# A change to a kernel

A Trainium2 kernel in raw Bass. Each change is traced through the code before it is run; then its result is given, and at the end why.

## The inputs

From the reference program:

~~~python
kernel_name = 'mk_adaln_attn_ffn_d1_seqx_r2_7b9f08'
~~~

The reference program's inputs, by name, type and shape:

~~~text
x: float32 [64, 128, 512]
cond_1024: float32 [64, 512]
L0_cond_W_z: float32 [512, 512]
L0_cond_U_z: float32 [512, 512]
L0_cond_C_z: float32 [512, 512]
L0_cond_b_z: float32 [512]
L0_cond_W_r: float32 [512, 512]
L0_cond_U_r: float32 [512, 512]
L0_cond_C_r: float32 [512, 512]
L0_cond_b_r: float32 [512]
L0_cond_W: float32 [512, 512]
L0_cond_U: float32 [512, 512]
L0_cond_C: float32 [512, 512]
L0_cond_b: float32 [512]
L0_attn_W: float32 [512, 512]
L0_attn_bias: float32 [512]
L0_cond2_weight: float32 [512, 512]
L0_ffn_W_r: float32 [512, 512]
L0_ffn_W_k: float32 [512, 512]
L0_ffn_W_v: float32 [512, 512]
L0_ffn_mu_r: float32 [512]
L0_ffn_mu_k: float32 [512]
~~~

## The kernel

This version passes the check below. Parts that the changes do not touch are left out, as marked.

~~~python
from contextlib import ExitStack
import numpy as np
import concourse.bass as bass
from concourse import mybir
F32 = mybir.dt.float32
F32R = mybir.dt.float32r
F16 = mybir.dt.float16
U32 = mybir.dt.uint32
ALU = mybir.AluOpType
ACT = mybir.ActivationFunctionType
AX_X = mybir.AxisListType.X
RMAX = bass.bass_isa.ReduceOp.max
P = 128
B, T, D = 64, 128, 512
KT = D // P
STEPS = 4
WINDOWS = T // STEPS
N = STEPS * B
HALF = KT // 2
STATE_SCALE = 2.0 ** 14
WEIGHT_TOP = 2.0 ** 14
TINY = 2.0 ** -90
EXPONENT = 0x7F800000
PASSES = ((0, 0), (0, 1), (1, 0))
EPS = 1e-08
YS_SCALE = float(np.float32(1.0) / np.sqrt(np.float32(D)))
W16 = ["attn", "u_r", "u_z", "u_h"]
W32 = ["cond", "key", "gate", "value", "w_r", "w_z", "w_h"]
WC = ["c_r", "c_z", "c_h"]
SLOT_OF = {"w_r": 0, "u_r": 1, "c_r": 2, "w_z": 3, "u_z": 2, "c_z": 0, "w_h": 1, "u_h": 3, "c_h": 0,
           "attn": 2, "cond": 3, "cond_sq": 4, "key": 2, "gate": 3, "value": 2}
SPLIT_ORDER = ["w_r", "u_r", "w_z", "u_z", "w_h", "u_h", "attn", "cond", "key", "gate", "value"]
MAX_ORDER = [n for n in SPLIT_ORDER if n in W16]
B_R, B_Z, B_H, MU_R, MU_K = range(5)
NVEC = 5
PRODUCTS = ["attn", "hproj", "cond", "key", "gate", "value", "rproj", "zproj"]
def gru_ffn_kernel(nc, x, weights, small, bias_row, out):
    ctx = ExitStack()
    with ctx:
        def sb(name, shape, dt=F32):
            return ctx.enter_context(nc.sbuf_tensor(name, shape, dt))
        def sem(name):
            return ctx.enter_context(nc.semaphore(name))
        def psum(name, shape):
            return ctx.enter_context(nc.psum_tensor(name, shape, F32))
        wt = {n: sb("w_" + n, [P, 2, KT, D], F32R) for n in W32}
        wt |= {n: sb("w_" + n, [P, 2, KT, D], F16) for n in W16}
        x_parts = sb("x_parts", [P, 2, KT, N], F32R)
        with nc.sbuf_tensor("stage_ab", [P, 2, KT, D], F32) as stage_ab:
            pass
        a_parts = sb("a_parts", [P, 2, KT, N], F32R)
# ... lines 52 to 54 left out
        YW = (STEPS + 1) * B
        scratch = sb("scratch", [P, 5 * KT * N + KT * YW])
        bufs = scratch[:, 0:5 * KT * N].rearrange("p (i k n) -> p i k n", i=5, k=KT)
        rproj, zproj, hproj, x2, raw = (bufs[:, i] for i in range(5))
        yy = scratch[:, 5 * KT * N:5 * KT * N + KT * YW].rearrange("p (k n) -> p k n", k=KT)
        y_now = yy[:, :, B:YW]
        y_shift = yy[:, :, 0:N]
        def rows(first):
            return scratch[:, first * KT * N:first * KT * N + KT * D].rearrange("p (k m) -> p k m", k=KT)
        slots = [rows(0), rows(2), stage_ab[:, 0], stage_ab[:, 1], rows(3)]
# ... lines 65 to 68 left out
        rg, zg, hc, state = (work[:, i * KT * B:(i + 1) * KT * B].rearrange("p (k b) -> p k b", k=KT)
                             for i in range(4))
        bias_in, bias_sum = work[0:1, 0:D], work[0:1, D:2 * D]
        cond_v = {n: sb("v_" + n, [P, KT, B]) for n in WC}
        ys = sb("ys", [P, KT, B])
        demod = sb("demod", [P, KT, B])
        vec = sb("vec", [P, NVEC, KT])
        rest = sb("rest", [P, NVEC, KT])
        attn_bias = sb("attn_bias", [P, KT])
        wmax = sb("wmax", [P, len(W16)])
        wtop = sb("wtop", [P, len(W16)])
        wpow = sb("wpow", [P, len(W16)])
        wrec = sb("wrec", [P, len(W16)])
        wscale = sb("wscale", [P, len(W16)])
        unscale = sb("unscale", [P, len(W16)])
        zero = sb("zero", [P, 1])
        one = sb("one", [P, 1])
        ps_r, ps_z, ps_c = (psum("ps_" + n, [P, 2, KT, B])[:, 0] for n in "rzc")
        ps_even = [psum(f"ps_even{h}", [P, HALF, N]) for h in range(2)]
        ps_odd = [psum(f"ps_odd{h}", [P, HALF, N]) for h in range(2)]
        small_in = sem("small_in")
        stage_in = [sem(f"stage_in{i}") for i in range(max(SLOT_OF.values()))]
        consts_done, bias_done, bias_acc, bias_col = sem("consts_done"), sem("bias_done"), sem("bias_acc"), sem("bias_col")
        cgate_acc, cgate_taken = sem("cgate_acc"), sem("cgate_taken")
        scan_done, sq_done, demod_acc, demod_done = sem("scan_done"), sem("sq_done"), sem("demod_acc"), sem("demod_done")
        ysq_done, root_done = sem("ysq_done"), sem("root_done")
        max_done, top_done, pow_done, scale_done = sem("max_done"), sem("top_done"), sem("pow_done"), sem("scale_done")
        w_hi, w_lo = sem("w_hi"), sem("w_lo")
        cleared = sem("cleared")
        r_acc, z_acc, c_acc = sem("r_acc"), sem("z_acc"), sem("c_acc")
        acc = {n: sem(n + "_acc") for n in PRODUCTS}
        taken = {n: sem(n + "_taken") for n in PRODUCTS}
        r_pre, z_pre, c_pre = sem("r_pre"), sem("z_pre"), sem("c_pre")
        r_sig, z_sig, c_tanh = sem("r_sig"), sem("z_sig"), sem("c_tanh")
        rh_full, rh_hi, rh_ready = sem("rh_full"), sem("rh_hi"), sem("rh_ready")
        diff_done, zdiff_done, state_done = sem("diff_done"), sem("zdiff_done"), sem("state_done")
        h_hi, h_ready = sem("h_hi"), sem("h_ready")
        x_hi, x_ready = sem("x_hi"), sem("x_ready")
        x2_done, xs_done, xs_hi, xs_ready = sem("x2_done"), sem("xs_done"), sem("xs_hi"), sem("xs_ready")
        prev_k_tile, mix_k, xk_hi, xk_ready = sem("prev_k_tile"), sem("mix_k"), sem("xk_hi"), sem("xk_ready")
        prev_r_tile, mix_r, xr_hi, xr_ready = sem("prev_r_tile"), sem("mix_r"), sem("xr_hi"), sem("xr_ready")
        y_kept = sem("y_kept")
# ... lines 111 to 114 left out
        out_stored = [sem(f"out_stored{h}") for h in range(2)]
        def wait(eng, semaphore, value):
            if not isinstance(value, int) or value > 0:
                eng.wait_ge(semaphore, value)
        def halves(g, h):
            return 2 * g + h + 1
        def half(buf, h):
            return buf[:, HALF * h:HALF * h + HALF]
        def over_time(a):
            k = a.shape[1]
            return a.unsqueeze(2).broadcast_to([P, k, STEPS, B])
        def by_time(a):
            return a.rearrange("p k (t b) -> p k t b", t=STEPS)
        def at_step(a, s):
            return a[:, :, s * B:(s + 1) * B]
        def occupants(name):
            names = list(SLOT_OF)
            return [n for n in names[:names.index(name)] if SLOT_OF[n] == SLOT_OF[name]]
        def staged(eng, name):
            eng.wait_ge(stage_in[SLOT_OF[name]], 16 * (len(occupants(name)) + 1))
            return slots[SLOT_OF[name]]
        def used_up(eng, name):
            if name in WC:
                eng.wait_ge(cgate_acc, WC.index(name) + 1)
            elif name == "cond_sq":
                eng.wait_ge(demod_acc, 1)
            else:
                eng.wait_ge(w_lo, SPLIT_ORDER.index(name) + 1)
        def weights_split(eng, name):
            eng.wait_ge(w_hi, SPLIT_ORDER.index(name) + 1)
            eng.wait_ge(w_lo, SPLIT_ORDER.index(name) + 1)
        block = ctx.enter_context(nc.Block())
        @block.sync
        def _(sp):
            def load_raw(g):
                for h in range(2):
                    sp.dma_start(half(raw, h), x[g][:, HALF * h:HALF * h + HALF]).then_inc(raw_in[h], 16)
            def load_res(g):
                for h in range(2):
                    wait(sp, out_stored[h], 16 * g)
                    sp.dma_start(half(x2, h), x[g][:, HALF * h:HALF * h + HALF]).then_inc(res_in[h], 16)
            sp.dma_start(vec[:, :, :], small[:, 0:NVEC * KT]).then_inc(small_in, 16)
            sp.dma_start(ys[:, :, :], small[:, NVEC * KT:NVEC * KT + KT * B]).then_inc(small_in, 16)
            sp.dma_start(bias_in, bias_row).then_inc(small_in, 16)
            load_raw(0)
            for name in weights:
                if name == "value":
                    used_up(sp, "cond_sq")
                    load_res(0)
                    load_raw(1)
                if occupants(name):
                    used_up(sp, occupants(name)[-1])
                sp.dma_start(slots[SLOT_OF[name]], weights[name]).then_inc(stage_in[SLOT_OF[name]], 16)
            def window(g, gru=True, proj=True):
                if proj:
                    sp.wait_ge(kact_ready, halves(g - 1, 1))
                    load_raw(g + 1)
                for h in range(2):
                    sp.wait_ge(out_ready, halves(g - 1, h))
                    sp.dma_start(out[g - 1][:, HALF * h:HALF * h + HALF], half(x2, h)).then_inc(out_stored[h], 16)
                if gru:
                    load_res(g)
            with sp.Fori(1, WINDOWS - 1) as g:
                window(g)
            window(WINDOWS - 1, proj=False)
            window(WINDOWS, gru=False, proj=False)
            for h in range(2):
                sp.wait_ge(out_stored[h], 16 * WINDOWS)
        @block.tensor
        def _(pe):
            def tile_product(ps_tile, w, data, m, ks, first, last, **group):
                for k in ks:
                    for i, (wp, dp) in enumerate(PASSES):
                        mm = pe.matmul(ps_tile, w[:, wp, k, m * P:(m + 1) * P], data(dp, k),
                                       start=first and k == ks[0] and i == 0,
                                       stop=last and k == ks[-1] and i == len(PASSES) - 1, **group)
                return mm
            def step_product(ps, w, data, done):
                for m in range(KT):
                    mm = tile_product(ps[:, m], wt[w], data, m, range(KT), True, True)
                mm.then_inc(done, 1)
            def reset_update(g, s):
                wait(pe, h_ready, STEPS * g + s)
                step_product(ps_r, "u_r", lambda dp, k: hist[:, dp, k, (s - 1) % STEPS], r_acc)
                step_product(ps_z, "u_z", lambda dp, k: hist[:, dp, k, (s - 1) % STEPS], z_acc)
            def candidate(g, s):
                pe.wait_ge(rh_ready, STEPS * g + s + 1)
                step_product(ps_c, "u_h", lambda dp, k: rh_parts[:, dp, k], c_acc)
            def by_rows(name, ps, w, data, m):
                mm = tile_product(ps[m // HALF][:, m % HALF], wt[w], data, m, range(KT), True, True)
                if m % HALF == HALF - 1:
                    mm.then_inc(acc[name], 1)
            def by_cols(name, ps, w, data, k):
                for m in range(KT):
                    mm = tile_product(ps[m // HALF][:, m % HALF], wt[w], data, m, [k],
                                      k == 0 and m % HALF == 0, k == KT - 1, skip_group_check=True)
                    if k == KT - 1 and m % HALF == HALF - 1:
                        mm.then_inc(acc[name], 1)
            def parts(buf):
                return lambda dp, k: buf[:, dp, k]
            def attn(g, ms, gru=True):
                for m in ms:
                    if m % HALF == 0:
                        if gru:
                            pe.wait_ge(taken["rproj"], halves(g, m // HALF))
                        else:
                            pe.wait_ge(taken["gate"], halves(g - 2, m // HALF))
                            wait(pe, h_ready, STEPS * g)
                    by_rows("attn", ps_even, "attn", lambda dp, k: hist[:, dp, k].rearrange("p t b -> p (t b)"), m)
            def hidden_proj(g, ms):
                for m in ms:
                    if m % HALF == 0:
                        wait(pe, taken["zproj"], halves(g, m // HALF))
                    by_rows("hproj", ps_odd, "w_h", parts(x_parts), m)
            def cond(g, ms):
                for m in ms:
                    if m == 0:
                        pe.wait_ge(xs_ready, halves(g - 1, 1))
                    if m % HALF == 0:
                        pe.wait_ge(taken["attn"], halves(g - 1, m // HALF))
                    by_rows("cond", ps_even, "cond", parts(a_parts), m)
            def key(g, ks, gru=True):
                for k in ks:
                    if k == 0:
                        if gru:
                            pe.wait_ge(taken["hproj"], halves(g, 1))
                        else:
                            pe.wait_ge(taken["value"], halves(g - 2, 1))
                    if k % HALF == 0:
                        pe.wait_ge(xk_ready, halves(g - 1, k // HALF))
                    by_cols("key", ps_odd, "key", parts(b_parts), k)
            def gate(g, ks):
                for k in ks:
                    if k == 0:
                        pe.wait_ge(taken["cond"], halves(g - 1, 1))
                    if k % HALF == 0:
                        pe.wait_ge(xr_ready, halves(g - 1, k // HALF))
                    by_cols("gate", ps_even, "gate", parts(x_parts), k)
            def value(g, ks):
                for k in ks:
                    if k == 0:
                        weights_split(pe, "value")
                        pe.wait_ge(taken["key"], halves(g - 1, 1))
                    if k % HALF == 0:
                        pe.wait_ge(kact_ready, halves(g - 1, k // HALF))
                    by_cols("value", ps_odd, "value", parts(a_parts), k)
            def reset_proj(g, ms, tail=True):
                for m in ms:
                    if m == 0:
                        pe.wait_ge(x_ready, halves(g + 1, 1))
                    if m % HALF == 0 and tail:
                        pe.wait_ge(taken["gate"], halves(g - 1, m // HALF))
                    if m % HALF == 0 and not tail:
                        wait(pe, taken["rproj"], halves(g, m // HALF))
                    by_rows("rproj", ps_even, "w_r", parts(x_parts), m)
            def update_proj(g, ms, tail=True):
                for m in ms:
                    if m % HALF == 0 and tail:
                        pe.wait_ge(taken["value"], halves(g - 1, m // HALF))
                    if m % HALF == 0 and not tail:
                        wait(pe, taken["hproj"], halves(g, m // HALF))
                    by_rows("zproj", ps_odd, "w_z", parts(x_parts), m)
            def window(g, gru=True, tail=True, proj=True):
                every = range(KT)
                if gru:
                    reset_update(g, 0)
                if tail:
                    attn(g, every, gru)
                if gru:
                    hidden_proj(g, every)
                    candidate(g, 0)
                if tail:
                    cond(g, every)
                if gru:
                    reset_update(g, 1)
                if tail:
                    key(g, range(0, 3), gru)
                if gru:
                    candidate(g, 1)
                if tail:
                    key(g, range(3, 4), gru)
                    gate(g, range(0, 2))
                if gru:
                    reset_update(g, 2)
                if tail:
                    gate(g, range(2, 4))
                    value(g, range(0, 1))
                if gru:
                    candidate(g, 2)
                if tail:
                    value(g, range(1, 4))
                if gru:
                    reset_update(g, 3)
                if proj:
                    reset_proj(g, every, tail)
                if gru:
                    candidate(g, 3)
                if proj:
                    update_proj(g, every, tail)
            def condition(name, ps):
                w = staged(pe, name)
                for m in range(KT):
                    for k in range(KT):
                        mm = pe.matmul(ps[:, m], w[:, k, m * P:(m + 1) * P], ys[:, k], start=k == 0, stop=k == KT - 1)
                mm.then_inc(cgate_acc, 1)
            pe.wait_ge(consts_done, 3)
            pe.wait_ge(bias_done, 1)
            for m in range(KT):
                mm = pe.matmul(ps_odd[1][:, 0, m:m + 1], bias_sum[:, m * P:(m + 1) * P], one[0:1, :],
                               start=True, stop=True)
            mm.then_inc(bias_acc, 1)
            pe.wait_ge(small_in, 48)
            pe.wait_ge(x_ready, halves(0, 1))
            weights_split(pe, "w_r")
            for m in range(KT):
                by_rows("rproj", ps_even, "w_r", parts(x_parts), m)
            condition("c_r", ps_r)
            weights_split(pe, "w_z")
            pe.wait_ge(bias_col, 1)
            for m in range(KT):
                by_rows("zproj", ps_odd, "w_z", parts(x_parts), m)
            condition("c_z", ps_z)
            condition("c_h", ps_c)
            pe.wait_ge(cgate_taken, len(WC))
            pe.wait_ge(cleared, 2)
            weights_split(pe, "u_h")
            reset_update(0, 0)
            hidden_proj(0, range(KT))
            candidate(0, 0)
            reset_update(0, 1)
            candidate(0, 1)
            reset_update(0, 2)
            candidate(0, 2)
            pe.wait_ge(taken["rproj"], halves(0, 0))
            pe.wait_ge(sq_done, 1)
            pe.wait_ge(ysq_done, 2)
            w = slots[SLOT_OF["cond_sq"]]
            for m in range(KT):
                for k in range(KT):
                    mm = pe.matmul(ps_even[0][:, 0, m * B:(m + 1) * B], w[:, k, m * P:(m + 1) * P], ysq[:, k],
                                   start=k == 0, stop=k == KT - 1)
            mm.then_inc(demod_acc, 1)
            reset_update(0, 3)
            pe.wait_ge(demod_done, 1)
# ... lines 359 to 367 left out
        def _(act):
            def sigmoid(buf, pre, done, n):
                act.wait_ge(pre, n)
                act.activation(buf, buf, ACT.Sigmoid).then_inc(done, 1)
            def gates(g, s):
                n = STEPS * g + s + 1
                sigmoid(rg, r_pre, r_sig, n)
                sigmoid(zg, z_pre, z_sig, n)
            def tanh(g, s):
                n = STEPS * g + s + 1
                act.wait_ge(c_pre, n)
                act.activation(hc, hc, ACT.Tanh).then_inc(c_tanh, 1)
            def take_attn(q, h):
                if h == 0:
                    wait(act, out_ready, halves(q - 1, 1))
                act.wait_ge(acc["attn"], halves(q, h))
                for m in range(HALF):
                    a = act.activation(y_now[:, HALF * h + m], ps_even[h][:, m], ACT.Identity,
                                       bias=attn_bias[:, HALF * h + m:HALF * h + m + 1],
                                       scale=unscale[:, W16.index("attn"):W16.index("attn") + 1])
                a.then_inc(taken["attn"], 1)
            def split_hi(dst, src, ready, done, q, h):
                act.wait_ge(ready, halves(q, h))
                act.copy(half(dst[:, 0], h), half(src, h)).then_inc(done, 1)
            def prev(q, h, mu, done, last_reader):
                wait(act, last_reader, halves(q, h))
                if last_reader is x_ready:
                    act.wait_ge(taken["cond"], halves(q, h))
                for m in range(HALF * h, HALF * h + HALF):
                    act.mul(raw[:, m], y_shift[:, m], rest[:, mu, m:m + 1]).then_inc(done, 1)
            def keep_last(q):
                act.wait_ge(prev_r_tile, KT * (q + 1))
                act.copy(yy[:, :, 0:B], yy[:, :, N:YW]).then_inc(y_kept, 1)
            def relu(q, h):
                act.wait_ge(acc["key"], halves(q, h))
                act.wait_ge(xr_ready, halves(q, h))
                act.activation(half(raw, h), ps_odd[h][:, :, :], ACT.Relu).then_inc(taken["key"], 1)
            def take_gate(q, h):
                act.wait_ge(y_kept, q + 1)
                act.wait_ge(acc["gate"], halves(q, h))
                act.activation(half(y_now, h), ps_even[h][:, :, :], ACT.Sigmoid).then_inc(taken["gate"], 1)
            def split_x(g, h, tail=True):
                act.wait_ge(raw_in[h], 16 * (g + 1))
                if tail:
                    act.wait_ge(acc["gate"], halves(g - 2, 1))
                elif g > 0:
                    act.wait_ge(acc["hproj"], halves(g - 1, 1))
                act.copy(half(x_parts[:, 0], h), half(raw, h)).then_inc(x_hi, 1)
            def window(g, gru=True, tail=True, proj=True):
                q = g - 1
                if gru:
                    gates(g, 0)
                if tail:
                    take_attn(q, 0)
                    take_attn(q, 1)
                    split_hi(a_parts, y_now, xs_done, xs_hi, q, 0)
                    split_hi(a_parts, y_now, xs_done, xs_hi, q, 1)
                if gru:
                    tanh(g, 0)
                if tail:
                    prev(q, 0, MU_K, prev_k_tile, x_ready)
                    split_hi(b_parts, raw, mix_k, xk_hi, q, 0)
                    prev(q, 1, MU_K, prev_k_tile, x_ready)
                if gru:
                    sigmoid(rg, r_pre, r_sig, STEPS * g + 2)
                if tail:
                    split_hi(b_parts, raw, mix_k, xk_hi, q, 1)
                    prev(q, 0, MU_R, prev_r_tile, xk_ready)
                if gru:
                    sigmoid(zg, z_pre, z_sig, STEPS * g + 2)
                if tail:
                    split_hi(x_parts, raw, mix_r, xr_hi, q, 0)
                    prev(q, 1, MU_R, prev_r_tile, xk_ready)
                if gru:
                    tanh(g, 1)
                if tail:
                    split_hi(x_parts, raw, mix_r, xr_hi, q, 1)
                    keep_last(q)
                    relu(q, 0)
                    relu(q, 1)
                    split_hi(a_parts, raw, relu_sq, kact_hi, q, 0)
                    split_hi(a_parts, raw, relu_sq, kact_hi, q, 1)
                if gru:
                    gates(g, 2)
                if tail:
                    take_gate(q, 0)
                    take_gate(q, 1)
                if gru:
                    tanh(g, 2)
                if proj:
                    split_x(g + 1, 0, tail)
                    split_x(g + 1, 1, tail)
                if gru:
                    gates(g, 3)
                    tanh(g, 3)
            def split_weight(name):
                w = staged(act, name)
                if name in W16:
                    i = W16.index(name)
                    act.wait_ge(scale_done, 2 * MAX_ORDER.index(name) + 1)
                    act.mul(wt[name][:, 0], w, wscale[:, i:i + 1]).then_inc(w_hi, 1)
                else:
                    act.copy(wt[name][:, 0], w).then_inc(w_hi, 1)
            def condition(name, ps, b):
                act.wait_ge(cgate_acc, WC.index(name) + 1)
                for m in range(KT):
                    a = act.activation(cond_v[name][:, m], ps[:, m], ACT.Identity, bias=vec[:, b, m:m + 1])
                a.then_inc(cgate_taken, 1)
            split_x(0, 0, tail=False)
            split_x(0, 1, tail=False)
            act.wait_ge(small_in, 48)
            act.wait_ge(bias_acc, 1)
            act.copy(attn_bias[:, :], ps_odd[1][:, 0, 0:KT]).then_inc(bias_col, 1)
            split_weight("w_r")
            split_weight("u_r")
            split_weight("w_z")
            condition("c_r", ps_r, B_R)
            split_weight("u_z")
            split_weight("w_h")
            condition("c_z", ps_z, B_Z)
            split_weight("u_h")
            condition("c_h", ps_c, B_H)
            gates(0, 0)
            tanh(0, 0)
            gates(0, 1)
            tanh(0, 1)
            gates(0, 2)
            split_weight("attn")
            tanh(0, 2)
            split_weight("cond")
            act.wait_ge(demod_done, 1)
            act.activation(droot, dvar, ACT.Sqrt).then_inc(root_done, 1)
            split_weight("key")
            split_x(1, 0, tail=False)
            split_x(1, 1, tail=False)
            gates(0, 3)
            split_weight("gate")
            tanh(0, 3)
            split_weight("value")
            with act.Fori(1, WINDOWS - 1) as g:
                window(g)
            window(WINDOWS - 1, proj=False)
            window(WINDOWS, gru=False, proj=False)
        @block.gpsimd
        def _(pool):
            for n, name in enumerate(MAX_ORDER):
                i = W16.index(name)
                pool.wait_ge(max_done, n + 1)
                pool.partition_all_reduce(wtop[:, i:i + 1], wmax[:, i:i + 1], P, RMAX).then_inc(top_done, 1)
            def square(q, h):
                pool.wait_ge(taken["key"], halves(q, h))
                pool.tensor_tensor(half(raw, h), half(raw, h), half(raw, h), ALU.mult).then_inc(relu_sq, 1)
            def residual(q, h):
                pool.wait_ge(taken["value"], halves(q, h))
                pool.tensor_tensor(half(x2, h), half(x2, h), half(y_now, h), ALU.add).then_inc(out_ready, 1)
            def window(g):
                for stage_of in (square, residual):
                    for h in range(2):
                        stage_of(g - 1, h)
            with pool.Fori(1, WINDOWS + 1) as g:
                window(g)
        @block.vector
        def _(dve):
            def add_projection(dst, ps, w, name, proj, g, s, acc_sem, done):
                if s == 0:
                    dve.wait_ge(taken[name], halves(g, 1))
                dve.wait_ge(acc_sem, STEPS * g + s + 1)
                i = W16.index(w)
                dve.scalar_tensor_tensor(dst, ps, unscale[:, i:i + 1], at_step(proj, s), ALU.mult, ALU.add).then_inc(done, 1)
            def reset_pre(g, s):
                add_projection(rg, ps_r, "u_r", "rproj", rproj, g, s, r_acc, r_pre)
            def reset_mul(g, s):
                dve.wait_ge(r_sig, STEPS * g + s + 1)
                dve.tensor_tensor(rg, rg, state, ALU.mult).then_inc(rh_full, 1)
            def reset_split(g, s):
                n = STEPS * g + s + 1
                dve.wait_ge(rh_full, n)
                dve.tensor_copy(rh_parts[:, 0], rg).then_inc(rh_hi, 1)
                dve.wait_ge(rh_hi, n)
                dve.tensor_tensor(rh_parts[:, 1], rg, rh_parts[:, 0], ALU.subtract).then_inc(rh_ready, 1)
            def reset(g, s):
                reset_pre(g, s)
                reset_mul(g, s)
                reset_split(g, s)
            def update(g, s):
                add_projection(zg, ps_z, "u_z", "zproj", zproj, g, s, z_acc, z_pre)
            def candidate_pre(g, s):
                add_projection(hc, ps_c, "u_h", "hproj", hproj, g, s, c_acc, c_pre)
            def blend(g, s):
                n = STEPS * g + s + 1
                dve.wait_ge(c_tanh, n)
                dve.scalar_tensor_tensor(hc, hc, STATE_SCALE, state, ALU.mult, ALU.subtract).then_inc(diff_done, 1)
                dve.wait_ge(diff_done, n)
                dve.wait_ge(z_sig, n)
                dve.tensor_tensor(hc, hc, zg, ALU.mult).then_inc(zdiff_done, 1)
                dve.wait_ge(zdiff_done, n)
                dve.tensor_tensor(state, state, hc, ALU.add).then_inc(state_done, 1)
                dve.wait_ge(state_done, n)
                dve.tensor_copy(hist[:, 0, :, s], state).then_inc(h_hi, 1)
                dve.wait_ge(h_hi, n)
                dve.tensor_tensor(hist[:, 1, :, s], state, hist[:, 0, :, s], ALU.subtract).then_inc(h_ready, 1)
            def new_state(g, s):
                candidate_pre(g, s)
                blend(g, s)
            def take_proj(name, g, h, dst, ps, v):
                dve.wait_ge(acc[name], halves(g, h))
                dve.tensor_tensor(by_time(half(dst, h)), by_time(ps[h]), over_time(half(cond_v[v], h)), ALU.add)\
                    .then_inc(taken[name], 1)
            def take_rproj(g, h):
                take_proj("rproj", g, h, rproj, ps_even, "c_r")
            def take_zproj(g, h):
                take_proj("zproj", g, h, zproj, ps_odd, "c_z")
            def take_hproj(g, h):
                take_proj("hproj", g, h, hproj, ps_odd, "c_h")
            def split_lo(dst, src, hi, done, q, h):
                dve.wait_ge(hi, halves(q, h))
                dve.tensor_tensor(half(dst[:, 1], h), half(src, h), half(dst[:, 0], h).bitcast(F32), ALU.subtract)\
                    .then_inc(done, 1)
            def style(q, h):
                dve.wait_ge(taken["attn"], halves(q, h))
                dve.wait_ge(res_in[h], 16 * (q + 1))
                dve.tensor_tensor(half(x2, h), half(x2, h), half(y_now, h), ALU.add).then_inc(x2_done, 1)
                dve.wait_ge(x2_done, halves(q, h))
                dve.tensor_tensor(by_time(half(y_now, h)), by_time(half(x2, h)), over_time(half(ys, h)), ALU.mult)\
                    .then_inc(xs_done, 1)
            def take_cond(q, h):
                dve.wait_ge(acc["cond"], halves(q, h))
                dve.tensor_tensor(by_time(half(y_now, h)), by_time(ps_even[h]), over_time(half(demod, h)), ALU.mult)\
                    .then_inc(taken["cond"], 1)
            def mix(q, h, mu, prev_tile, done):
                dve.wait_ge(taken["cond"], halves(q, h))
                for m in range(HALF * h, HALF * h + HALF):
                    dve.wait_ge(prev_tile, KT * q + m + 1)
                    d = dve.scalar_tensor_tensor(raw[:, m], y_now[:, m], vec[:, mu, m:m + 1], raw[:, m],
                                                 ALU.mult, ALU.add)
                d.then_inc(done, 1)
            def take_value(q, h):
                dve.wait_ge(acc["value"], halves(q, h))
                dve.wait_ge(taken["gate"], halves(q, h))
                dve.tensor_tensor(half(y_now, h), half(y_now, h), ps_odd[h][:, :, :], ALU.mult)\
                    .then_inc(taken["value"], 1)
            def window(g, gru=True, tail=True, proj=True):
                q = g - 1
                if gru:
# ... lines 612 to 671 left out
                if proj:
                    take_zproj(g + 1, 0)
                    take_zproj(g + 1, 1)
            def largest(name):
                i = W16.index(name)
                dve.tensor_reduce(wmax[:, i:i + 1], staged(dve, name).rearrange("p k m -> p (k m)"), AX_X, ALU.max,
                                  apply_absolute_value=True).then_inc(max_done, 1)
            def scale(name):
                i, n = W16.index(name), MAX_ORDER.index(name)
                dve.wait_ge(top_done, n + 1)
                dve.tensor_scalar(wtop[:, i:i + 1], wtop[:, i:i + 1], TINY, None, ALU.max).then_inc(pow_done, 1)
                dve.wait_ge(pow_done, 3 * n + 1)
                dve.tensor_scalar(wpow[:, i:i + 1].bitcast(U32), wtop[:, i:i + 1].bitcast(U32), EXPONENT, None,
                                  ALU.bitwise_and).then_inc(pow_done, 1)
                dve.wait_ge(pow_done, 3 * n + 2)
                dve.reciprocal(wrec[:, i:i + 1], wpow[:, i:i + 1]).then_inc(pow_done, 1)
                dve.wait_ge(pow_done, 3 * n + 3)
                dve.tensor_scalar(wscale[:, i:i + 1], wrec[:, i:i + 1], WEIGHT_TOP, None, ALU.mult).then_inc(scale_done, 1)
                dve.tensor_scalar(unscale[:, i:i + 1], wpow[:, i:i + 1], 1.0 / (WEIGHT_TOP * STATE_SCALE), None,
                                  ALU.mult).then_inc(scale_done, 1)
            def split_weight(name):
                w, w_split = staged(dve, name), wt[name]
                dve.wait_ge(w_hi, SPLIT_ORDER.index(name) + 1)
                if name in W16:
                    i = W16.index(name)
                    dve.wait_ge(scale_done, 2 * MAX_ORDER.index(name) + 2)
                    dve.scalar_tensor_tensor(w_split[:, 1].rearrange("p k m -> p (k m)"),
                                             w.rearrange("p k m -> p (k m)"), wscale[:, i:i + 1],
                                             w_split[:, 0].rearrange("p k m -> p (k m)"), ALU.mult, ALU.subtract)\
                        .then_inc(w_lo, 1)
                else:
                    dve.tensor_tensor(w_split[:, 1], w, w_split[:, 0].bitcast(F32), ALU.subtract).then_inc(w_lo, 1)
            dve.memset(zero[:, :], 0.0).then_inc(consts_done, 1)
            dve.memset(one[:, :], 1.0).then_inc(consts_done, 1)
            dve.memset(hist[:, :, :, STEPS - 1], 0.0).then_inc(cleared, 1)
            dve.wait_ge(small_in, 48)
            dve.tensor_scalar(rest[:, :, :], vec[:, :, :], -1.0, 1.0, ALU.mult, ALU.add).then_inc(consts_done, 1)
            dve.wait_ge(consts_done, 1)
            dve.tensor_tensor_scan(bias_sum, zero[0:1, :].broadcast_to([1, D]), bias_in, 0.0, ALU.add, ALU.add)\
                .then_inc(bias_done, 1)
            split_lo(x_parts, raw, x_hi, x_ready, 0, 0)
            split_lo(x_parts, raw, x_hi, x_ready, 0, 1)
            split_weight("w_r")
            largest("u_r")
            scale("u_r")
            split_weight("u_r")
            split_weight("w_z")
            largest("u_z")
            scale("u_z")
            split_weight("u_z")
            split_weight("w_h")
            largest("u_h")
            scale("u_h")
            dve.wait_ge(cgate_acc, 3)
            dve.wait_ge(cgate_taken, 2)
            take_rproj(0, 0)
            take_rproj(0, 1)
            take_zproj(0, 0)
            take_zproj(0, 1)
            split_weight("u_h")
            dve.wait_ge(bias_acc, 1)
            dve.memset(state, 0.0).then_inc(cleared, 1)
            dve.wait_ge(cleared, 2)
            dve.wait_ge(cgate_taken, 3)
            reset(0, 0)
            update(0, 0)
            dve.tensor_scalar(ys[:, :, :], ys[:, :, :], YS_SCALE, None, ALU.mult).then_inc(ysq_done, 1)
            take_hproj(0, 0)
            take_hproj(0, 1)
            new_state(0, 0)
            dve.wait_ge(ysq_done, 1)
            dve.tensor_tensor(ysq, ys[:, :, :], ys[:, :, :], ALU.mult).then_inc(ysq_done, 1)
            w = staged(dve, "attn")
            for k in range(KT):
# ... lines 746 to 755 left out
            dve.wait_ge(x_ready, halves(0, 1))
            dve.tensor_tensor(slots[SLOT_OF["cond_sq"]], w, w, ALU.mult).then_inc(sq_done, 1)
            reset(0, 2)
            update(0, 2)
# ... lines 760 to 767 left out
            dve.wait_ge(demod_done, 2)
            dve.tensor_tensor(dtmp, dinv, dinv, ALU.mult).then_inc(demod_done, 1)
            dve.wait_ge(demod_done, 3)
            dve.tensor_tensor(dtmp, dtmp, dvar, ALU.mult).then_inc(demod_done, 1)
            dve.wait_ge(demod_done, 4)
            dve.tensor_scalar(dtmp, dtmp, -0.5, 1.5, ALU.mult, ALU.add).then_inc(demod_done, 1)
            dve.wait_ge(demod_done, 5)
            dve.tensor_tensor(demod[:, :, :], dinv, dtmp, ALU.mult).then_inc(demod_done, 1)
            dve.wait_ge(demod_done, 6)
            reset(0, 3)
            update(0, 3)
            split_lo(x_parts, raw, x_hi, x_ready, 1, 0)
            split_lo(x_parts, raw, x_hi, x_ready, 1, 1)
            split_weight("key")
            take_rproj(1, 0)
            take_rproj(1, 1)
            new_state(0, 3)
            split_weight("gate")
            take_zproj(1, 0)
            take_zproj(1, 1)
            split_weight("value")
            dve.memset(yy[:, :, 0:B], 0.0).then_inc(cleared, 1)
            dve.wait_ge(cleared, 3)
            with dve.Fori(1, WINDOWS - 1) as g:
                window(g)
            window(WINDOWS - 1, proj=False)
            window(WINDOWS, gru=False, proj=False)
def kernel(**inputs):
    import concourse.bacc as bacc
    from concourse.bass_utils import run_bass_kernel_spmd as run
    f32 = {n: np.ascontiguousarray(a) for n, a in inputs.items()}
    def weight(name, turned=False):
        a = f32[name].T if turned else f32[name]
        return np.ascontiguousarray(a.reshape(KT, P, D).transpose(1, 0, 2))
    def columns(a):
        return a.reshape(KT, P, -1).transpose(1, 0, 2).reshape(P, -1)
# ... lines 804 to 821 left out
    dram = {n: nc.dram_tensor(n, a.shape, F32, kind="ExternalInput").ap() for n, a in arrays.items()}
    out = nc.dram_tensor("out", (WINDOWS, P, KT, N), F32, kind="ExternalOutput").ap()
# ... lines 824 to 828 left out
~~~

## The check

Each version is built for the chip and then run in the instruction-level simulator with its race detector on. The run must end, and the outputs must be finite and agree with the reference within bounds. A version can fail by a data race, a semaphore race, a deadlock, NaN or inf, wrong values, a read of memory that it has not written, or a refusal by the build. The simulator fills memory that was never written with NaN and refuses most reads of bytes that still belong to an earlier tile.

## Change 1, to the kernel above

~~~diff
--- before.py
+++ after.py
@@ -27,9 +27,11 @@
 W16 = ["attn", "u_r", "u_z", "u_h"]
 W32 = ["cond", "key", "gate", "value", "w_r", "w_z", "w_h"]
 WC = ["c_r", "c_z", "c_h"]
-SLOT_OF = {"w_r": 0, "u_r": 1, "c_r": 2, "w_z": 3, "u_z": 2, "c_z": 0, "w_h": 1, "u_h": 3, "c_h": 0,
+SLOT_OF = {"c_r": 2, "w_r": 0, "u_r": 1, "w_z": 3, "u_z": 2, "c_z": 0, "w_h": 1, "u_h": 3, "c_h": 0,
            "attn": 2, "cond": 3, "cond_sq": 4, "key": 2, "gate": 3, "value": 2}
 SPLIT_ORDER = ["w_r", "u_r", "w_z", "u_z", "w_h", "u_h", "attn", "cond", "key", "gate", "value"]
+LOW_BY = {"dve": ["w_r", "u_r", "u_z", "u_h", "attn", "cond"],
+          "pool": ["w_z", "w_h", "key", "gate", "value"]}
 MAX_ORDER = [n for n in SPLIT_ORDER if n in W16]
 B_R, B_Z, B_H, MU_R, MU_K = range(5)
 NVEC = 5
@@ -83,7 +85,7 @@
         unscale = sb("unscale", [P, len(W16)])
         zero = sb("zero", [P, 1])
         one = sb("one", [P, 1])
-        ps_r, ps_z, ps_c = (psum("ps_" + n, [P, 2, KT, B])[:, 0] for n in "rzc")
+        ps_r, ps_z, ps_c = (psum("ps_" + n, [P, 2, KT, B]) for n in "rzc")
         ps_even = [psum(f"ps_even{h}", [P, HALF, N]) for h in range(2)]
         ps_odd = [psum(f"ps_odd{h}", [P, HALF, N]) for h in range(2)]
         small_in = sem("small_in")
@@ -93,11 +95,12 @@
         scan_done, sq_done, demod_acc, demod_done = sem("scan_done"), sem("sq_done"), sem("demod_acc"), sem("demod_done")
         ysq_done, root_done = sem("ysq_done"), sem("root_done")
         max_done, top_done, pow_done, scale_done = sem("max_done"), sem("top_done"), sem("pow_done"), sem("scale_done")
-        w_hi, w_lo = sem("w_hi"), sem("w_lo")
+        w_hi, w_lo = sem("w_hi"), {e: sem("w_lo_" + e) for e in LOW_BY}
         cleared = sem("cleared")
         r_acc, z_acc, c_acc = sem("r_acc"), sem("z_acc"), sem("c_acc")
         acc = {n: sem(n + "_acc") for n in PRODUCTS}
         taken = {n: sem(n + "_taken") for n in PRODUCTS}
+        r_part, z_part, c_part = sem("r_part"), sem("z_part"), sem("c_part")
         r_pre, z_pre, c_pre = sem("r_pre"), sem("z_pre"), sem("c_pre")
         r_sig, z_sig, c_tanh = sem("r_sig"), sem("z_sig"), sem("c_tanh")
         rh_full, rh_hi, rh_ready = sem("rh_full"), sem("rh_hi"), sem("rh_ready")
@@ -139,10 +142,14 @@
             elif name == "cond_sq":
                 eng.wait_ge(demod_acc, 1)
             else:
-                eng.wait_ge(w_lo, SPLIT_ORDER.index(name) + 1)
+                low_done(eng, name)
+        def low_done(eng, name):
+            for e, names in LOW_BY.items():
+                if name in names:
+                    eng.wait_ge(w_lo[e], names.index(name) + 1)
         def weights_split(eng, name):
             eng.wait_ge(w_hi, SPLIT_ORDER.index(name) + 1)
-            eng.wait_ge(w_lo, SPLIT_ORDER.index(name) + 1)
+            low_done(eng, name)
         block = ctx.enter_context(nc.Block())
         @block.sync
         def _(sp):
@@ -191,7 +198,10 @@
                 return mm
             def step_product(ps, w, data, done):
                 for m in range(KT):
-                    mm = tile_product(ps[:, m], wt[w], data, m, range(KT), True, True)
+                    rows = slice(m * P, (m + 1) * P)
+                    for k in range(KT):
+                        pe.matmul(ps[:, :, m], wt[w][:, 0, k, rows], data(slice(0, 2), k), start=k == 0, stop=False)
+                        mm = pe.matmul(ps[:, 0, m], wt[w][:, 1, k, rows], data(0, k), start=False, stop=k == KT - 1)
                 mm.then_inc(done, 1)
             def reset_update(g, s):
                 wait(pe, h_ready, STEPS * g + s)
@@ -315,7 +325,7 @@
                 w = staged(pe, name)
                 for m in range(KT):
                     for k in range(KT):
-                        mm = pe.matmul(ps[:, m], w[:, k, m * P:(m + 1) * P], ys[:, k], start=k == 0, stop=k == KT - 1)
+                        mm = pe.matmul(ps[:, 0, m], w[:, k, m * P:(m + 1) * P], ys[:, k], start=k == 0, stop=k == KT - 1)
                 mm.then_inc(cgate_acc, 1)
             pe.wait_ge(consts_done, 3)
             pe.wait_ge(bias_done, 1)
@@ -324,22 +334,25 @@
                                start=True, stop=True)
             mm.then_inc(bias_acc, 1)
             pe.wait_ge(small_in, 48)
+            condition("c_r", ps_r)
             pe.wait_ge(x_ready, halves(0, 1))
             weights_split(pe, "w_r")
             for m in range(KT):
                 by_rows("rproj", ps_even, "w_r", parts(x_parts), m)
-            condition("c_r", ps_r)
+            condition("c_z", ps_z)
             weights_split(pe, "w_z")
             pe.wait_ge(bias_col, 1)
             for m in range(KT):
                 by_rows("zproj", ps_odd, "w_z", parts(x_parts), m)
-            condition("c_z", ps_z)
             condition("c_h", ps_c)
             pe.wait_ge(cgate_taken, len(WC))
-            pe.wait_ge(cleared, 2)
+            pe.wait_ge(cleared, 1)
+            weights_split(pe, "u_r")
+            weights_split(pe, "u_z")
+            reset_update(0, 0)
+            weights_split(pe, "w_h")
+            hidden_proj(0, range(KT))
             weights_split(pe, "u_h")
-            reset_update(0, 0)
-            hidden_proj(0, range(KT))
             candidate(0, 0)
             reset_update(0, 1)
             candidate(0, 1)
@@ -471,20 +484,20 @@
             def condition(name, ps, b):
                 act.wait_ge(cgate_acc, WC.index(name) + 1)
                 for m in range(KT):
-                    a = act.activation(cond_v[name][:, m], ps[:, m], ACT.Identity, bias=vec[:, b, m:m + 1])
+                    a = act.activation(cond_v[name][:, m], ps[:, 0, m], ACT.Identity, bias=vec[:, b, m:m + 1])
                 a.then_inc(cgate_taken, 1)
             split_x(0, 0, tail=False)
             split_x(0, 1, tail=False)
             act.wait_ge(small_in, 48)
             act.wait_ge(bias_acc, 1)
             act.copy(attn_bias[:, :], ps_odd[1][:, 0, 0:KT]).then_inc(bias_col, 1)
+            condition("c_r", ps_r, B_R)
             split_weight("w_r")
             split_weight("u_r")
             split_weight("w_z")
-            condition("c_r", ps_r, B_R)
+            condition("c_z", ps_z, B_Z)
             split_weight("u_z")
             split_weight("w_h")
-            condition("c_z", ps_z, B_Z)
             split_weight("u_h")
             condition("c_h", ps_c, B_H)
             gates(0, 0)
@@ -510,10 +523,15 @@
             window(WINDOWS, gru=False, proj=False)
         @block.gpsimd
         def _(pool):
-            for n, name in enumerate(MAX_ORDER):
-                i = W16.index(name)
+            def largest(name):
+                n, i = MAX_ORDER.index(name), W16.index(name)
                 pool.wait_ge(max_done, n + 1)
                 pool.partition_all_reduce(wtop[:, i:i + 1], wmax[:, i:i + 1], P, RMAX).then_inc(top_done, 1)
+            def split_weight(name):
+                w = staged(pool, name)
+                pool.wait_ge(w_hi, SPLIT_ORDER.index(name) + 1)
+                pool.tensor_tensor(wt[name][:, 1], w, wt[name][:, 0].bitcast(F32), ALU.subtract)\
+                    .then_inc(w_lo["pool"], 1)
             def square(q, h):
                 pool.wait_ge(taken["key"], halves(q, h))
                 pool.tensor_tensor(half(raw, h), half(raw, h), half(raw, h), ALU.mult).then_inc(relu_sq, 1)
@@ -524,18 +542,30 @@
                 for stage_of in (square, residual):
                     for h in range(2):
                         stage_of(g - 1, h)
+            largest("u_r")
+            split_weight("w_z")
+            largest("u_z")
+            split_weight("w_h")
+            largest("u_h")
+            largest("attn")
+            split_weight("key")
+            split_weight("gate")
+            split_weight("value")
             with pool.Fori(1, WINDOWS + 1) as g:
                 window(g)
         @block.vector
         def _(dve):
-            def add_projection(dst, ps, w, name, proj, g, s, acc_sem, done):
+            def add_projection(dst, ps, w, name, proj, g, s, acc_sem, part, done):
                 if s == 0:
                     dve.wait_ge(taken[name], halves(g, 1))
                 dve.wait_ge(acc_sem, STEPS * g + s + 1)
                 i = W16.index(w)
-                dve.scalar_tensor_tensor(dst, ps, unscale[:, i:i + 1], at_step(proj, s), ALU.mult, ALU.add).then_inc(done, 1)
+                dve.scalar_tensor_tensor(dst, ps[:, 1], unscale[:, i:i + 1], at_step(proj, s), ALU.mult, ALU.add)\
+                    .then_inc(part, 1)
+                dve.wait_ge(part, STEPS * g + s + 1)
+                dve.scalar_tensor_tensor(dst, ps[:, 0], unscale[:, i:i + 1], dst, ALU.mult, ALU.add).then_inc(done, 1)
             def reset_pre(g, s):
-                add_projection(rg, ps_r, "u_r", "rproj", rproj, g, s, r_acc, r_pre)
+                add_projection(rg, ps_r, "u_r", "rproj", rproj, g, s, r_acc, r_part, r_pre)
             def reset_mul(g, s):
                 dve.wait_ge(r_sig, STEPS * g + s + 1)
                 dve.tensor_tensor(rg, rg, state, ALU.mult).then_inc(rh_full, 1)
@@ -550,9 +580,9 @@
                 reset_mul(g, s)
                 reset_split(g, s)
             def update(g, s):
-                add_projection(zg, ps_z, "u_z", "zproj", zproj, g, s, z_acc, z_pre)
+                add_projection(zg, ps_z, "u_z", "zproj", zproj, g, s, z_acc, z_part, z_pre)
             def candidate_pre(g, s):
-                add_projection(hc, ps_c, "u_h", "hproj", hproj, g, s, c_acc, c_pre)
+                add_projection(hc, ps_c, "u_h", "hproj", hproj, g, s, c_acc, c_part, c_pre)
             def blend(g, s):
                 n = STEPS * g + s + 1
                 dve.wait_ge(c_tanh, n)
@@ -698,9 +728,9 @@
                     dve.scalar_tensor_tensor(w_split[:, 1].rearrange("p k m -> p (k m)"),
                                              w.rearrange("p k m -> p (k m)"), wscale[:, i:i + 1],
                                              w_split[:, 0].rearrange("p k m -> p (k m)"), ALU.mult, ALU.subtract)\
-                        .then_inc(w_lo, 1)
+                        .then_inc(w_lo["dve"], 1)
                 else:
-                    dve.tensor_tensor(w_split[:, 1], w, w_split[:, 0].bitcast(F32), ALU.subtract).then_inc(w_lo, 1)
+                    dve.tensor_tensor(w_split[:, 1], w, w_split[:, 0].bitcast(F32), ALU.subtract).then_inc(w_lo["dve"], 1)
             dve.memset(zero[:, :], 0.0).then_inc(consts_done, 1)
             dve.memset(one[:, :], 1.0).then_inc(consts_done, 1)
             dve.memset(hist[:, :, :, STEPS - 1], 0.0).then_inc(cleared, 1)
@@ -715,11 +745,9 @@
             largest("u_r")
             scale("u_r")
             split_weight("u_r")
-            split_weight("w_z")
             largest("u_z")
             scale("u_z")
             split_weight("u_z")
-            split_weight("w_h")
             largest("u_h")
             scale("u_h")
             dve.wait_ge(cgate_acc, 3)
@@ -728,10 +756,10 @@
             take_rproj(0, 1)
             take_zproj(0, 0)
             take_zproj(0, 1)
-            split_weight("u_h")
             dve.wait_ge(bias_acc, 1)
             dve.memset(state, 0.0).then_inc(cleared, 1)
             dve.wait_ge(cleared, 2)
+            split_weight("u_h")
             dve.wait_ge(cgate_taken, 3)
             reset(0, 0)
             update(0, 0)
@@ -778,14 +806,11 @@
             update(0, 3)
             split_lo(x_parts, raw, x_hi, x_ready, 1, 0)
             split_lo(x_parts, raw, x_hi, x_ready, 1, 1)
-            split_weight("key")
             take_rproj(1, 0)
             take_rproj(1, 1)
             new_state(0, 3)
-            split_weight("gate")
             take_zproj(1, 0)
             take_zproj(1, 1)
-            split_weight("value")
             dve.memset(yy[:, :, 0:B], 0.0).then_inc(cleared, 1)
             dve.wait_ge(cleared, 3)
             with dve.Fori(1, WINDOWS - 1) as g:
~~~

### Trace

1. The hunks in order.
 - `SLOT_OF` moves `c_r` to the front; `LOW_BY` divides the low-half splits between `dve` and `pool`.
 - `ps_r`, `ps_z` and `ps_c` become the full `[P, 2, KT, B]`.
 - `w_lo` becomes two semaphores, and `r_part`, `z_part`, `c_part` are new. `used_up` and `weights_split` go through `low_done`.
 - `step_product` issues two matmuls per `k`, one of them 128 columns wide.
 - PE `condition` writes `ps[:, 0, m]`; `c_r` and `c_z` move earlier; the single `u_h` wait becomes `u_r`, `u_z`, `w_h`, `u_h`; `cleared` drops to 1.
 - ACT `condition` follows.
 - Pool gains `split_weight` for `w_z`, `w_h`, `key`, `gate`, `value`.
 - `add_projection` takes two instructions.
 - DVE loses those five splits, and `u_h` moves later.

2. Slot order. Slot 0 is `w_r, c_z, c_h`; slot 1 is `u_r, w_h`; slot 2 is `c_r, u_z, attn, key, value`; slot 3 is `w_z, u_h, cond, gate`. Moving `c_r` leaves each slot's order as it was, so `16 * (len(occupants(name)) + 1)` is unchanged: 16 for `c_r`, 80 for `value`. The order of `weights` itself is in left-out lines.

3. PSUM layout. 2 × 4 × 64 × 4 B = 2048 B, exactly one bank. For m = 0, k = 0, the first matmul has `start=True` and writes `ps[:, :, 0]`, 128 columns in two runs of 64. The second adds `w_lo * d_hi` into `ps[:, 0, 0]`. For m = 1 the start clears the bank's written bits; the Trainium skill's PSUM page says bits and not data are cleared, and m = 0 is already complete. At m = 3, k = 3 the increment sits on the last matmul. Half 0 holds hi·hi + lo·hi and half 1 holds hi·lo, the three `PASSES` products. How the group check treats half 1, which sees no `stop=True`, the skill does not say.

4. `add_projection`. The first instruction reads `ps[:, 1]` and writes `dst`; `dve.wait_ge(part, STEPS * g + s + 1)` closes the read of `dst` by the second. At g = 0, s = 0 the value is 1; at g = 5, s = 2 it is 23. Each instruction has one PSUM tensor input. ACT reads `rg` only after `r_pre`, incremented by the second.

5. Early weights on PE. `reset_update(0, 0)` uses `u_r` and `u_z`: `low_done` waits for DVE counts 2 and 3, and DVE now splits `w_r, u_r, u_z, u_h` in that order. `cleared` at 1 covers the `hist` memset; `state` is second on the same queue and is not read by these matmuls. `ps_r` and `ps_z` are free because `cgate_taken` reached 3.

6. Can the start deadlock? Pool runs `largest u_r`, `w_z`, `largest u_z`, `w_h`, `largest u_h`. `w_z` needs `w_hi` 3; ACT reaches it after `u_r`, whose scale needs only `top_done` 1. `w_h` needs `w_hi` 5, behind ACT's `condition("c_z", ...)`, which needs `cgate_acc` 2. PE's `c_z` needs slot 0 reloaded after DVE's first low split and needs nothing later from Pool. No cycle appears.

7. The five removed DVE splits each carried an implied order: all later DVE work followed the read of the stage slot. Each one is checked against what next overwrites its slot.
 - `w_z`, slot 3: next is the DMA of `u_h`, and `used_up(sp, "w_z")` waits for Pool count 1. Ordered.
 - `w_h`, slot 1, aliasing `hproj` and `x2`: `take_hproj(0, 0)` waits for `acc["hproj"]`, and PE ran `weights_split(pe, "w_h")` before `hidden_proj`. Ordered. `load_res(0)` waits for `demod_acc`, later on PE. Ordered.
 - `key`, slot 2: the DMA of `value` waits for Pool count 3. Ordered.

8. `value`, slot 2, is `stage_ab[:, 0]`. `stage_ab` is released by `pass` at the end of its `with`, and the next allocation is `a_parts`. `stage_ab[:, 0]` is 4 × 512 × 4 = 8192 B per partition; `a_parts` is 2 × 4 × 256 × 4 = 8192 B. Thus `a_parts` lies over slot 2. Question: what makes the first write of `a_parts` come after Pool's read of `value`?

 The read is `pool.tensor_tensor(wt[name][:, 1], w, ...)`, after `w_hi` 11, incrementing `w_lo["pool"]` to 5. The write is ACT's `split_hi(a_parts, y_now, xs_done, xs_hi, 0, 0)` in `window(1)`, which waits only for `xs_done` 1.

9. The chain back from `xs_done` 1. DVE's `style(0, 0)` waits for `taken["attn"]` 1, `res_in[0]` 16 and its own `x2_done`. `taken["attn"]` comes from ACT after `acc["attn"]`; for `h == 0`, `wait(act, out_ready, halves(-1, 1))` has value 0 and is skipped. PE's `attn(1, ...)` waits for `taken["rproj"]`. `res_in` comes from `load_res(0)`, issued before the `value` DMA. None of these waits for Pool count 5.

 PE's only printed wait for `value` is `weights_split(pe, "value")` inside `value()`, after attention, `cond`, `key` and `gate`, hence after `a_parts` was filled. Before the change, `split_weight("value")` stood on DVE ahead of `style`, whose `xs_done` released ACT. That order left with the removed line; ACT's own copy of `value` only covers ACT's read. Pool's `square` and `residual` follow its split, but nobody waits for them this early.

10. Remaining places. `gate` in slot 3 would similarly meet whatever follows `a_parts` in the freed space; that allocation and PE lines 359 to 367 are left out. DVE window lines 612 to 671 are left out too; the printed ACT window has no wait for the Pool low count, and the diff adds none to the unseen parts. The Pool subtraction uses SBUF operands only, so the Pool ban on PSUM is not touched.

11. Weighing. The arithmetic, the PSUM halves and the start-up order hold. The `value` read on Pool and the `a_parts` write on ACT touch the same bytes with no semaphore path between them. Whichever is first in time, the pair is unordered, which a race detector should report. The forecast is a data race in SBUF at the first tail window. The residual doubt is an unseen wait or a refusal over the accumulation group.

Verdict before the run: it fails with a data race (chance of passing: 9 in 100).

### Result

The version failed with a data race.

~~~text
RaceCondition: Single-core race (core 0)
WRITE(a_parts) without proper synchronization with prior op READ(stage_ab) which is Pool instruction #19, but this WRITE is only synchronized with Pool instructions through #18.
Prior Instruction I-3030 :  PL TensorTensor wait:S[w_hi]>=11 out=[dt.float32r@w_value_set+2048:[[4096, 128], [1, 2048]]] in=[dt.float32@stage_ab_set:[[4096, 128], [1, 2048]], dt.float32@w_value_set:[[4096, 128], [1, 2048]]] op=AluOpType.subtract  update:S[w_lo_pool]++1
Current Instruction I-2799 : ACT TensorCopy wait:S[xs_done]>=R[Activation_tmp_2788] out=[dt.float32r@a_parts_set:[[2048, 128], [1, 512]]] in=[dt.float32@scratch_set+5184:[[6400, 128], [320, 2], [1, 256]]]  update:S[xs_hi]++1
~~~

## Trying a fix

Steps 8 and 9 found this fault: Pool #19 is the `value` subtraction reading `stage_ab`, incrementing `w_lo_pool` to 5; the ACT write of `a_parts` waits only for `xs_done` and is covered through #18. ACT must wait for count 5 before its windows.

~~~diff
--- before.py
+++ after.py
@@ -518,4 +518,5 @@
             tanh(0, 3)
             split_weight("value")
+            low_done(act, "value")
             with act.Fori(1, WINDOWS - 1) as g:
                 window(g)
~~~

`low_done(act, "value")` waits for Pool count 5, which also covers `key` and `gate`, before any window write by ACT. DVE's low half of `a_parts` follows through `xs_hi`. No cycle shows: Pool needs `w_hi` 11, which ACT has already issued, and staging that depends on earlier low splits. The allocation after `a_parts` is likely `b_parts`, whose high half also comes from ACT. A later fault in the left-out DVE window remains the main risk. Chance of passing: 88 in 100.

The patched version passed the check.

The run confirms that Pool count 5 before ACT's windows is enough for the check, with no deadlock; the patched version was not run on a chip. The patch cures the fault and keeps the splits on Pool. It gives up the overlap of Pool's `value` split with ACT's first window, including `gates(1, 0)`, which never touches `a_parts`. The forecast's placing of `b_parts` is a guess at left-out lines, marked likely.

## Why change 1 failed

The rule, from the code and the message, is that a write over aliased bytes must be ordered after the other engine's read, by a wait on the reader's semaphore or by a chain of waits that leads back to that read. Before the change DVE's own `split_weight("value")` stood ahead of `style` on its queue, so `xs_done` carried the order. The Trainium skill's overview says engines run in parallel and synchronize only through semaphores, so a late Pool read could corrupt the low half of `value` on a chip too.

The trace in hindsight. One detail is false: step 9 says that ACT's `wait(act, out_ready, halves(-1, 1))` is skipped, but the first window runs inside `act.Fori`, where the value is not a Python int, so the wait is issued and the value 0 lets it pass at once; the conclusion stands. Steps 8 and 9 decided the case. Recounted: 80 for `value` in slot 2, 8192 bytes on each side, `halves(-1, 1)` equal to 0, Pool count 5.

Step 10's second suspicion, `gate`, rested partly on the left-out allocations; the reported write is of `a_parts`, which lies over slot 2, while Pool reads `gate` from slot 3. The patched version's wait for count 5 covers `gate` as well, which is count 4 on the same queue. The open doubt of step 3, over half 1 seeing no `stop=True`, is settled as far as the build and simulator go, since the patched version keeps those matmuls.

To carry over. When a staging read moves to another engine, list what reuses its bytes, including buffers allocated over a released tensor, and check that each first writer is ordered after the new reader's read, by a wait on its semaphore or by a chain of waits, and does not still rest on the old engine's queue order.
